# A change to a kernel

A Trainium2 kernel in raw Bass. Each change is traced through the code before it is run; then its result is given, and at the end why.

## The inputs

From the reference program:

~~~python
kernel_name = 'mk_decoder_postln_d1_seqx_r8_44c269'
~~~

The reference program's inputs, by name, type and shape:

~~~text
x: float32 [32, 64, 256]
ctx_512: float32 [32, 64, 64]
L0_attn_Wq: float32 [192, 256]
L0_attn_Wk: float32 [192, 256]
L0_attn_Wv: float32 [384, 256]
L0_attn_Wa: float32 [6, 256]
L0_attn_Wb: float32 [6, 256]
L0_attn_A_log: float32 [6]
L0_attn_dt_bias: float32 [6]
L0_attn_conv_q_w: float32 [192, 1, 4]
L0_attn_conv_k_w: float32 [192, 1, 4]
L0_attn_conv_v_w: float32 [384, 1, 4]
L0_attn_Wg: float32 [384, 256]
L0_attn_norm_w: float32 [64]
L0_attn_Wo: float32 [256, 384]
L0_xattn_q_norm_w: float32 [256]
L0_xattn_k_norm_w: float32 [64]
L0_xattn_w_out: float32 [256, 256]
L0_ffn_wa: float32 [256, 16]
L0_ffn_rg: float32 [16, 256, 128]
L0_ffn_rgb: float32 [16, 128]
L0_ffn_rw1: float32 [16, 256, 128]
L0_ffn_rb1: float32 [16, 128]
L0_ffn_rw2: float32 [16, 128, 256]
L0_ffn_rb2: float32 [16, 256]
L0_ffn_sg: float32 [2, 256, 128]
L0_ffn_sgb: float32 [2, 128]
L0_ffn_sw1: float32 [2, 256, 128]
L0_ffn_sb1: float32 [2, 128]
L0_ffn_sw2: float32 [2, 128, 256]
L0_ffn_sb2: float32 [2, 256]
~~~

## The kernel

This version passes the check below. Parts that the changes do not touch are left out, as marked.

~~~python
from contextlib import ExitStack
import numpy as np
import concourse.bass as bass
from concourse import mybir
F32 = mybir.dt.float32
BF16 = mybir.dt.bfloat16
U32 = mybir.dt.uint32
ALU = mybir.AluOpType
ACT = mybir.ActivationFunctionType
AXX = mybir.AxisListType.X
B, T, D = 32, 64, 256
NTOK = B * T
P = 128
NT = NTOK // P
KD = D // P
H, DK, DV = 6, 32, 64
HH = H // 2
KR = HH * DK
HV = H * DV
KSZ = 4
GT = 512
# ... lines 22 to 25 left out
ROWS = [KR] * 4 + [P] * 3
# ... lines 27 to 31 left out
E, SH, F = 16, 2, 128
# ... lines 33 to 37 left out
S_WEIGHT = D + 1
XG, XS, YO, GC, RB = 16, 8, 8, 2, 8
# ... lines 40 to 45 stand in the diff
C_ID = 0
C_LTRI = C_ID + P
# ... lines 48 to 51 left out
C_HM = C_HSEL + 32
# ... lines 53 to 100 left out
W_GB = W_NORM + 1
W_B1 = W_GB + NE
NCOL = W_B1 + NE
def at(count):
    return count + HEAD
# ... lines 106 to 112 left out
def build(nc, xt_d, x_d, ctx_d, consts_d, row_d, col_d, wc_d, wg_d, wo_d, wout_d, wa_d, wexp_d, b1_d, b2_d, out_d):
    with ExitStack() as ctx:
# ... lines 115 to 121 left out
        def dma_sem(name):
            return ctx.enter_context(nc.semaphore(name))
# ... lines 124 to 130 left out
        inverse_dr = nc.dram_tensor("inverse_dr", [2, B, NB, BL, H * BL], F32, kind="Internal").ap()
# ... lines 132 to 134 left out
        idb = sb("idb", P, BF16)
        negb = sb("negb", 2 * T, BF16)
        xT = sb("xT", KD * NTOK)
        xn = sb("xn", NT * D)
        arena = sb("arena", 4 * NTOK)
# ... lines 140 to 158 left out
        work = sb("work", 12 * 1024)
        ident = consts[:, C_ID:C_ID + P]
        tmask = consts[:, C_TM:C_TM + T]
        ps = ctx.enter_context(nc.psum_tensor("ps", [P, 8, 512], F32))
        x3 = xn[:].rearrange("p (n d) -> p n d", d=D)
# ... lines 164 to 174 left out
        rq_tab = small[:, 7 * NT * H:7 * NT * H + NT]
        s_cst = dma_sem("weights_and_constants_in")
        s_wg = dma_sem("gate_weights_in")
# ... lines 178 to 184 stand in the diff
        s_att_in = [dma_sem(f"attention_in{b}") for b in range(2)]
        s_cpl_in = dma_sem("couplings_in")
        s_nn_in = dma_sem("inverses_in")
# ... lines 188 to 211 left out
        BANK = [0, 1, 2, 3, 0, 1, 2]
        taps = colp[:, W_TAP:W_TAP + NCH * KSZ].rearrange("p (j k) -> p j k", k=KSZ)
# ... lines 214 to 221 stand in the diff
        s_dmm = counted("pe", "decay_sums_ready")
        s_kmm = counted("pe", "products_ready")
# ... lines 224 to 226 left out
        s_dg = counted("act", "diagonal_blocks_staged")
        rb_flat = xT[:, 0:H * BL * BL]
        rb = rb_flat.rearrange("p (i h t) -> p h i t", h=H, i=BL)
        nb_flat = xT[:, H * BL * BL:2 * H * BL * BL]
        nb = nb_flat.rearrange("p (i h t) -> p h i t", h=H, i=BL)
        nt_flat = arena[:, 4608:6144]
        tmp = arena[:, 7680:8064].rearrange("p (h n) -> p h n", h=H)
        s_inv = counted("dve", "inversion_step")
        zsel = consts[:, C_HM:C_HM + 2]
        qsel = consts[:, C_HM + 2:C_HM + 4]
        grouped = "p (m h c) -> p m h c"
        att = arena[:, 3072:6144].rearrange("p (u m h t) -> p u m h t", u=2, m=GP, h=H)
        cpl = work[:, 5120:6656].rearrange(grouped, m=GP, h=H)
# ... lines 240 to 247 stand in the diff
        xr = work[:, 10496:11008].rearrange("p (u c) -> p u c", u=2)
# ... lines 249 to 257 stand in the diff
        s_sgr = counted("pool", "gate_scaled")
        s_np = counted("pool", "upper_inverse_spread")
        s_mp = counted("pe", "merge_pe_step")
# ... lines 261 to 268 stand in the diff
            return at(LARGE_KEPT * g + step)
        def of_dve(g, step):
            return at(RIGHT_READY * g + step)
# ... lines 272 to 283 left out
        s_bn = counted("dve", "layernorm_stats_step")
        s_sd = counted("act", "layernorm_scale_step")
        s_rsd = counted("dve", "last_layernorm_scale_ready")
        s_x1 = counted("dve", "first_layernorm_done")
        s_rq = counted("dve", "query_square_mean_ready")
        kx = xT[:, 3072:4096].rearrange("p (u f y g r z c) -> p u f y g r z c", u=2, f=2, y=2, g=2, r=2, z=2)
        def key_block(n):
            flat = arena[:, n * 512:(n + 1) * 512] if n < 6 else work[:, (n - 6) * 512:(n - 5) * 512]
            return flat
# ... lines 293 to 329 left out
        s_ke = counted("act", "softmax_key_blocks_ready")
# ... lines 331 to 431 left out
        def _(sp):
# ... lines 433 to 443 left out
            sp.dma_start(x3, x_d.rearrange("(n p) d -> p n d", p=P)).then_inc(s_xn, 16)
# ... lines 445 to 452 left out
            sp.dma_start(slots_dr[:, S_DEST:S_DEST + 2].rearrange("(j p) c -> p j c", p=P).bitcast(U32),
# ... lines 454 to 467 stand in the diff
                                 ).then_inc(s_blk_in, 16)
            for n in range(NT):
                store_matrices(n)
                if 10 <= n < 10 + NB:
                    load_blocks(0, B // 2, [n - 10])
            load_blocks(B // 2, B, range(NB))
            def load_attention(g):
                if g >= 2:
                    sp.wait_ge(s_o, at(GP * (g - 1)))
                sp.dma_start(att[:, g % 2].rearrange("p m h t -> p m (h t)"),
                             mats_dr[GP * g:GP * (g + 1), :, 0:H * T].rearrange("n p c -> p n c")).then_inc(s_att_in[g % 2], 16)
            def load_couplings(g):
                if g >= 1:
                    sp.wait_ge(s_mp, of_pe(g - 1, LARGE_COUPLED))
                sp.dma_start(cpl.rearrange("p m h t -> p m (h t)"),
# ... lines 483 to 521 stand in the diff
            sp.dma_start(wab[:].rearrange("p (k e) -> p k e", k=KD),
# ... lines 523 to 553 left out
        def _(pe):
# ... lines 555 to 629 left out
            def sum_decays(n):
# ... lines 631 to 636 left out
                pe.matmul(ps[:, u, 0:H * T], idb[:], over(negb[:, 0:T], 1, H), start=False, stop=True).then_inc(s_dmm, 1)
            def multiply_keys(n):
# ... lines 639 to 641 left out
                for f in range(2):
                    for s in range(2):
                        c = n * P + 64 * s
                        for h in range(HH):
                            rows = slice(DK * h, DK * h + DK)
                            mm = pe.matmul(ps[64 * s:64 * s + 64, 2 + HH * u + h, 4 * T * f:4 * T * f + 2 * T],
                                           arena[rows, (2 + f) * NTOK + c:(2 + f) * NTOK + c + T], qk[rows, f, :, c:c + T],
# ... lines 649 to 659 left out
            def turn_keys(n):
                pe.wait_ge(s_kx, at(2 * n + 2))
                if n >= 2:
                    pe.wait_ge(s_ke, at(n - 1))
# ... lines 664 to 670 stand in the diff
                turn_keys(n)
# ... lines 672 to 681 stand in the diff
                    for h in range(H):
                        for r, rows in enumerate(quarters):
                            c = 32 * (r % 2)
                            mm = pe.matmul(ps[rows, 4, (m * H + h) * BL:(m * H + h + 1) * BL], cpl[rows, m, h, c:c + 32],
                                           lower_n[rows, m, h, 0:BL], start=True, stop=True)
                mm.then_inc(s_mp, 1)
            def correct_small(g):
# ... lines 689 to 706 stand in the diff
                for a in range(2):
                    for m in range(2):
# ... lines 709 to 735 stand in the diff
                for h in range(H):
                    for s in range(2):
                        r = slice(64 * s, 64 * s + 64)
                        mm = pe.matmul(ps[r, 0, h * DV:(h + 1) * DV], r64[r, g % 2, n % GP, h, :],
                                       vt[r, n * HV + h * DV:n * HV + (h + 1) * DV], start=True, stop=True)
                mm.then_inc(s_w0, 1)
            def attend(n):
                g = n // GP
# ... lines 744 to 747 left out
                for h in range(H):
                    for s in range(2):
                        r = slice(64 * s, 64 * s + 64)
                        mm = pe.matmul(ps[r, 1, h * DV:(h + 1) * DV], att[r, g % 2, n % GP, h, :],
# ... lines 752 to 760 left out
            def project(n):
                pe.wait_ge(s_ote, at(n + 1))
                if n >= 1:
                    pe.wait_ge(s_xr, at(n))
# ... lines 765 to 772 stand in the diff
                if i + 1 < NT:
                    solve(i + 1)
                if 2 <= i < NT + 2:
                    project(i - 2)
# ... lines 777 to 784 stand in the diff
                if n >= 1:
# ... lines 786 to 791 left out
            def score(n):
# ... lines 793 to 795 left out
                for r in range(4):
                    pe.matmul(ps[:, r, 0:4 * T], idb[:], over(causb, 1, 4), start=True, stop=False)
                for f in range(2):
                    for s in range(2):
                        q = slice(64 * s, 64 * s + 64)
                        for r in range(4):
                            rows = slice(32 * r, 32 * r + 32)
                            mm = pe.matmul(ps[q, r, f * P:(f + 1) * P], qT[rows, n % 2, f, q], keys_of(n, f, s, rows),
# ... lines 804 to 943 left out
            def next_experts(j):
                _, found = nc.values_load_multi_w_load_instructions(
# ... lines 946 to 973 left out
        def _(act):
            start_counts(act, "act")
            act.wait_ge(s_cst, 64)
            def keep_gates(g):
                for m in range(SPG):
# ... lines 979 to 981 left out
                    act.activation(ab[:, bass.ds(n * 2 * H, 2 * H)], ps[:, 4 + m % 2, HV:NGATE],
                                   ACT.Copy).then_inc(s_gev, 1)
            def first_tap(g, j):
                act.wait_ge(s_proj, at(NCH * g + j + 1))
                act.wait_ge(s_silu, at(bank_free(j, g)))
                act.activation(ybuf[0:ROWS[j], BANK[j], :], ps[0:ROWS[j], BANK[j], :], ACT.Copy,
                               scale=taps[0:ROWS[j], j, KSZ - 1:KSZ]).then_inc(s_tap0, 1)
# ... lines 989 to 996 left out
            def keep_squares(g):
                act.wait_ge(s_ss, at(g + 1))
                act.wait_ge(s_sst, at(g))
                act.activation(ssb, ps[:, 7, :], ACT.Copy).then_inc(s_ssev, 1)
            def keep_values(g, j):
                act.wait_ge(s_vtr, at(3 * g + j + 1))
                act.activation(
                    vt[:, bass.ds(SPG * HV * g, SPG * HV)].rearrange("p (m c) -> p m c", m=SPG)[:, :, j * P:(j + 1) * P],
                    ps[:, 6, :].rearrange("p (m c) -> p m c", m=SPG), ACT.Copy).then_inc(s_vev, 1)
# ... lines 1006 to 1018 left out
            act.wait_ge(s_zero, at(2))
            act.wait_ge(s_kd, at(2))
            act.activation(rk, rk, ACT.Sqrt, bias=eps, scale=1.0 / CKV).then_inc(s_ka, 1)
# ... lines 1022 to 1042 left out
            act.activation(a_t, a_t, ACT.Exp, scale=-1.0).then_inc(s_gk, 1)
            act.activation(b_t, ab3[:, :, H:2 * H], ACT.Exp, scale=-1.0).then_inc(s_gk, 1)
            act.activation(rowp[:, R_ALOG:R_ALOG + H], rowp[:, R_ALOG:R_ALOG + H], ACT.Exp).then_inc(s_gk, 1)
            act.wait_ge(s_gk, at(1))
            act.activation(a_t, a_t, ACT.Ln, bias=1.0).then_inc(s_gk, 1)
            act.wait_ge(s_gd, at(5))
            act.activation(nk3, n23[:, :, H:2 * H], ACT.Ln).then_inc(s_gk, 1)
            act.activation(rq3, n23[:, :, 0:H], ACT.Ln, scale=float(DK)).then_inc(s_gk, 1)
            act.wait_ge(s_gk, at(6))
            act.activation(tab(T_NK), tab(T_NK), ACT.Exp, scale=0.5).then_inc(s_gk, 1)
            act.activation(tab(T_RQ), tab(T_RQ), ACT.Exp, scale=-0.5).then_inc(s_gk, 1)
            def decay_factors(n):
                act.wait_ge(s_dmm, at(n + 1))
                if n >= 2:
                    act.wait_ge(s_mat, at(n - 1))
# ... lines 1058 to 1067 stand in the diff
                    decay_factors(n + 1)
                stage_diagonal(n)
            act.wait_ge(s_zero, at(3))
            act.wait_ge(s_mat, at(NT))
            act.wait_ge(s_kp, at(16))
            def spread_keys(n):
                if n >= 2:
                    act.wait_ge(s_kt, at(n - 1))
                heads = krope[:, n * CKV:(n + 1) * CKV].rearrange("p (f g c) -> p f g c", f=2, g=2)
                for z in range(2):
# ... lines 1078 to 1092 stand in the diff
                if g >= 2:
                    act.wait_ge(s_w0, at(GP * (g - 1)))
                act.activation(r64[:, g % 2, :, :, 0:32], upper_n, ACT.Copy, scale=qsel[:, 0:1]).then_inc(s_ma, 1)
# ... lines 1096 to 1103 stand in the diff
            def square_heads(n):
                act.wait_ge(s_og, at(n + 1))
# ... lines 1106 to 1108 left out
            def head_scales(n):
                act.wait_ge(s_ms, at(n + 1))
                act.activation(ms[:, n % 2, :], ms[:, n % 2, :], ACT.Ln, bias=eps, scale=1.0 / DV).then_inc(s_rms, 1)
# ... lines 1112 to 1114 left out
                act.activation(rs[:, n % 2, :], ms[:, n % 2, :], ACT.Exp, scale=-0.5).then_inc(s_rms, 1)
            def keep_heads(n):
                act.wait_ge(s_ot, at(n + 1))
                if n >= 2:
                    act.wait_ge(s_xo, at(n - 1))
# ... lines 1120 to 1133 stand in the diff
                if 0 <= i < NT:
                    square_heads(i)
# ... lines 1136 to 1141 left out
                g, k = divmod(i + 5, GP)
                if g < NGP and k == 0:
                    keep_small(g)
                if g < NGP and k == 1:
# ... lines 1146 to 1151 stand in the diff
                    act.wait_ge(s_sc, at(n - 1))
                act.activation(qT[:, n % 2].rearrange("p f n -> p (f n)"), turned_in[:, 0:D], ACT.Copy).then_inc(s_qe, 1)
            def exponentials(n):
                act.wait_ge(s_sub, at(n + 1))
                row = prob[:, n % 2].rearrange("p r h k -> p (r h k)")
                act.activation(row, row, ACT.Exp, scale=rq_tab[:, n:n + 1]).then_inc(s_exp, 1)
            def keep_exponentials(n):
                for f in range(2):
# ... lines 1160 to 1162 left out
                    act.activation(probT[:, n % 2, f, :], ps[:, 5, :], ACT.Copy).then_inc(s_pte, 1)
            def invert_sums(n):
# ... lines 1165 to 1167 left out
                act.activation(rsum[:, n % 2, :], attended[:, D:2 * D], ACT.Ln).then_inc(s_ln, 1)
                act.wait_ge(s_ln, at(n + 1))
                act.activation(rsum[:, n % 2, :], rsum[:, n % 2, :], ACT.Exp, scale=-1.0).then_inc(s_rr2, 1)
            def second_scale(n):
# ... lines 1172 to 1174 left out
                act.activation(rs2[:, n % 2, :], mv2[:, n % 2, 1:2], ACT.Ln, bias=eps).then_inc(s_r2, 1)
                act.wait_ge(s_r2, at(2 * n + 1))
                act.activation(rs2[:, n % 2, :], rs2[:, n % 2, :], ACT.Exp, scale=-0.5).then_inc(s_r2, 1)
            def keep_tokens(n):
                act.wait_ge(s_x2t, at(n + 1))
# ... lines 1180 to 1186 stand in the diff
            act.wait_ge(s_rqa, at(2))
            for i in range(NT + 3):
# ... lines 1189 to 1201 left out
            act.activation(elog_flat, logits, ACT.Exp, scale=-1.0).then_inc(s_el, 1)
            def keep_weights(g):
                act.wait_ge(s_lgt, at(g + 1))
                act.activation(combT[:, g * GT:(g + 1) * GT], ps[:, 4 + g, :], ACT.Copy).then_inc(s_lt, 1)
            def stage_rows(m):
                act.activation(xst[:, 4 * m:4 * m + 4, :, 0:D], over(x3[:, 4 * m:4 * m + 4, :], 2, 2), ACT.Copy).then_inc(s_xst, 1)
# ... lines 1208 to 1210 left out
            for g in range(NG):
                for e in range(SH):
# ... lines 1213 to 1216 left out
                    act.activation(hbuf[:, e, :], ps[:, e, :], ACT.Gelu,
                                   bias=colp[:, E + e + W_GB:E + e + W_GB + 1]).then_inc(s_ge, 1)
# ... lines 1219 to 1223 left out
            def keep_rows(j):
                act.wait_ge(s_xgt, at(j + 1))
                act.wait_ge(s_hh, at(j - 1))
                act.activation(xgT[:, j % 2].rearrange("p k n -> p (k n)"), ps[:, j % 2, 0:D], ACT.Copy).then_inc(s_xge, 1)
# ... lines 1228 to 1231 left out
            def keep_products(j):
                act.wait_ge(s_yt, at(j + 1))
                act.wait_ge(s_yo, at(j - 1))
                act.activation(yTb[:, j % 2, :], ps[:, 4 + j % 2, 0:P], ACT.Copy).then_inc(s_yte, 1)
# ... lines 1236 to 1245 left out
            def last_deviations(c):
                act.wait_ge(s_bn, at(2 * NT + 2 * GC * (c + 1)))
                act.activation(sd3[:, c, :], mv3[:, c, :, 1], ACT.Sqrt, bias=eps).then_inc(s_sd, 1)
            def last_rows(c):
                act.wait_ge(s_nb, at(c + 1))
                for t in range(GC):
                    n = GC * c + t
                    act.activation(ob[:, n, :], x3[:, n, :], ACT.Identity, scale=ri3[:, c, t:t + 1],
                                   bias=nb3[:, c, t:t + 1]).then_inc(s_ob, 1)
# ... lines 1255 to 1260 left out
        def _(dve):
# ... lines 1262 to 1267 left out
            dve.tensor_copy(idb[:], ident).then_inc(s_idb, 1)
            dve.tensor_copy(negb[:], consts[:, C_NEG:C_NEG + 2 * T]).then_inc(s_idb, 1)
# ... lines 1270 to 1292 left out
            dve.memset(eps, 1e-5).then_inc(s_zero, 1)
            dve.memset(eps16, HD * 1e-5).then_inc(s_zero, 1)
# ... lines 1295 to 1326 left out
            dve.reciprocal(c_t, c_t).then_inc(s_gd, 1)
# ... lines 1328 to 1344 stand in the diff
            dve.wait_ge(s_kmm, at(NT))
            dve.memset(nb_flat, 0.0).then_inc(s_inv, 1)
            dve.wait_ge(s_inv, at(1))
# ... lines 1348 to 1353 stand in the diff
                prod = tmp[:, :, 0:t * w].rearrange("p h (i c) -> p h i c", i=t)
                dve.wait_ge(s_inv, at(2 + 2 * k))
                dve.tensor_tensor(prod, over(rb[:, :, 0:t, t], 3, w), over(nb[:, :, t, t:BL], 2, t), ALU.mult).then_inc(s_inv, 1)
                dve.wait_ge(s_inv, at(3 + 2 * k))
                dve.tensor_tensor(nb[:, :, 0:t, t:BL], nb[:, :, 0:t, t:BL], prod, ALU.subtract).then_inc(s_inv, 1)
# ... lines 1359 to 1390 stand in the diff
                part = sg[:, n * HV:(n + 1) * HV]
                dve.tensor_tensor(part, ps[:, 1, 0:HV], part, ALU.mult).then_inc(s_og, 1)
# ... lines 1393 to 1398 left out
            def add_residual(n):
# ... lines 1400 to 1402 left out
                dve.tensor_tensor(xr[:, n % 2, :], ps[:, 3, 0:D], x3[:, n, :], ALU.add).then_inc(s_xr, 1)
            def row_moments(n):
# ... lines 1405 to 1423 stand in the diff
                if 2 <= i < NT + 2:
# ... lines 1425 to 1431 left out
                g, k = divmod(i + 5, GP)
# ... lines 1433 to 1441 stand in the diff
                dve.wait_ge(s_mx, at(n + 1))
                if n >= 2:
                    dve.wait_ge(s_pt, at(2 * (n - 1)))
                dve.tensor_tensor(prob[:, n % 2], scores, over(mxs[:, n % 2], 3, T), ALU.subtract).then_inc(s_sub, 1)
# ... lines 1446 to 1451 left out
            def add_softmax(n):
                dve.wait_ge(s_xp, at(n + 1))
                row = x3[:, n, :]
# ... lines 1455 to 1460 left out
                dve.bn_aggr(mv2[:, n % 2, :], bn2[:, n % 2, :]).then_inc(s_bn2, 1)
            def second_norm(n):
                dve.wait_ge(s_r2, at(2 * n + 2))
                row = x3[:, n, :]
                dve.tensor_scalar(row, row, mv2[:, n % 2, 0:1], rs2[:, n % 2, :], ALU.subtract, ALU.mult).then_inc(s_x2, 1)
# ... lines 1466 to 1549 left out
            def next_biases(j):
                _, found = nc.values_load_multi_w_load_instructions(
# ... lines 1552 to 1612 left out
        def _(pool):
# ... lines 1614 to 1617 left out
            def square_channels(g):
                for j in range(4):
                    pool.wait_ge(s_silu, at(NCH * g + j + 1))
                    pool.wait_ge(s_ss, at(g))
                    src = arena[0:KR, bass.ds(g * GT + j * NTOK, GT)]
                    pool.tensor_tensor(sqs[0:KR, j, :], src, src, ALU.mult).then_inc(s_sq, 1)
# ... lines 1624 to 1667 left out
            def scale_values(n):
                part = vt[:, n * HV:(n + 1) * HV].rearrange("p (h t) -> p h t", h=H)
                pool.tensor_tensor(part, part, over(small[:, n * H + T_NK * NT * H:n * H + T_NK * NT * H + H], 2, DV),
                                   ALU.mult).then_inc(s_vs, 1)
            def scale_gate(n):
                part = sg[:, n * HV:(n + 1) * HV].rearrange("p (h t) -> p h t", h=H)
                pool.tensor_tensor(part, part, over(small[:, n * H + T_RQ * NT * H:n * H + T_RQ * NT * H + H], 2, DV),
                                   ALU.mult).then_inc(s_sgr, 1)
            def norm_heads(n):
                pool.wait_ge(s_rms, at(2 * n + 2))
                part = sg[:, n * HV:(n + 1) * HV].rearrange("p (h t) -> p h t", h=H)
                pool.tensor_tensor(part, part, over(rs[:, n % 2, :], 2, DV), ALU.mult).then_inc(s_og2, 1)
            def spread_upper(g):
                pool.wait_ge(s_nn_in, 32 * (g + 1))
                if g >= 1:
                    pool.wait_ge(s_ma, of_act(g - 1, LEFT_READY))
                    pool.wait_ge(s_md, of_dve(g - 1, RIGHT_READY))
                pool.tensor_tensor(upper_n.rearrange("p m h (z c) -> p (m h) z c", z=2),
                                   over(nn[:, 0].rearrange("p m h c -> p (m h) c"), 2, 2),
                                   over(over(zsel, 1, GP * H), 3, BL), ALU.mult).then_inc(s_np, 1)
            for n in range(NT // 2):
                scale_values(n)
            pool.wait_ge(s_inv, at(2 * BL))
# ... lines 1691 to 1694 left out
            scale_gate(0)
# ... lines 1696 to 1705 stand in the diff
            def rotate_queries(n):
# ... lines 1707 to 1709 left out
                row = x3[:, n, :]
# ... lines 1711 to 1801 left out
~~~

## The check

Each version is built for the chip and then run in the instruction-level simulator with its race detector on. The run must end, and the outputs must be finite and agree with the reference within bounds. A version can fail by a data race, a semaphore race, a deadlock, NaN or inf, wrong values, a read of memory that it has not written, or a refusal by the build. The simulator fills memory that was never written with NaN and refuses most reads of bytes that still belong to an earlier tile.

## Change 1, to the kernel above

~~~diff
--- before.py
+++ after.py
@@ -40,6 +40,7 @@
 BL = 16
 NB = T // BL
 GP = 4
+ST = 4
 NGP = NT // GP
 HEAD = 16
 NEG = -1e30
@@ -178,7 +179,7 @@
         s_wo = dma_sem("out_weights_in")
         s_xt = [dma_sem(f"xt_in{g}") for g in range(NG)]
         s_xn = dma_sem("x_and_context_in")
-        s_mat_out = [dma_sem(f"matrices_and_blocks_out{u}") for u in range(2)]
+        s_mat_out = [dma_sem(f"matrices_and_blocks_out{u}") for u in range(ST)]
         s_blk_in = dma_sem("blocks_in")
         s_inv_out = [dma_sem(f"inverse_out{k}") for k in range(2)]
         s_out = [dma_sem(f"out_done{u}") for u in range(2)]
@@ -214,8 +215,8 @@
         def bank_free(j, g):
             return NCH * g + (j - 4 if j >= 4 else min(j + 4, 6 if j < 3 else 3) - NCH if j < 3 else 3 - NCH) + 1
         qk = arena[:].rearrange("p (w f n) -> p f w n", w=2, f=2)
-        mats = work[:, 5120:6656].rearrange("p (u w h t) -> p u w h t", u=2, w=2, h=H)
-        diag = work[:, 6656:7424].rearrange("p (u k c) -> p u k c", u=2, k=NB)
+        mats = work[:, 0:3072].rearrange("p (u w h t) -> p u w h t", u=ST, w=2, h=H)
+        diag = work[:, 3072:4608].rearrange("p (u k c) -> p u k c", u=ST, k=NB)
         gst = work[:, 7424:8192].rearrange("p (u h t) -> p u h t", u=2, h=H)
         est = work[:, 8192:8960].rearrange("p (u h t) -> p u h t", u=2, h=H)
         s_gst = counted("pool", "decays_spread")
@@ -240,8 +241,8 @@
         nn = work[:, 7424:8192].rearrange("p (f m h c) -> p f m h c", f=2, m=GP, h=H)
         lower_n = work[:, 8192:8960].rearrange(grouped, m=GP, h=H)
         upper_n = xT[:, 3072:3840].rearrange(grouped, m=GP, h=H)
-        cs = work[:, 6656:7424].rearrange(grouped, m=GP, h=H)
-        cl = arena[:, 6144:7680].rearrange(grouped, m=GP, h=H)
+        cs = work[:, 6656:7040].rearrange(grouped, m=GP, h=H)
+        cl = arena[:, 6144:6912].rearrange(grouped, m=GP, h=H)
         r64 = xT[:, 0:3072].rearrange("p (u m h c) -> p u m h c", u=2, m=GP, h=H)
         osq = work[:, 8960:9728].rearrange("p (u c) -> p u c", u=2)
         ogT = work[:, 9728:10496].rearrange("p (u k n) -> p u k n", u=2, k=3)
@@ -249,9 +250,9 @@
         ms = work[:, 11352:11364].rearrange("p (u c) -> p u c", u=2)
         rs = work[:, 11364:11376].rearrange("p (u c) -> p u c", u=2)
         bn = work[:, 11376:11388].rearrange("p (u c) -> p u c", u=2)
-        mv = work[:, 11388:11392].rearrange("p (u c) -> p u c", u=2)
+        mv = work[:, 11008:11040].rearrange("p (n c) -> p n c", n=NT)
         sd = work[:, 11392:11394].rearrange("p (u c) -> p u c", u=2)
-        rsd = work[:, 11394:11396].rearrange("p (u c) -> p u c", u=2)
+        rsd = work[:, 11040:11056]
         eps = work[:, 11396:11397]
         s_zero = counted("dve", "constants_and_padding_ready")
         s_vs = counted("pool", "values_scaled")
@@ -261,8 +262,8 @@
         s_ma = counted("act", "merge_act_step")
         s_md = counted("dve", "merge_dve_step")
         SMALL_COUPLED, SMALL_CORRECTED, LARGE_COUPLED, LARGE_CORRECTED = 1, 2, 4, 6
-        SMALL_KEPT, LEFT_READY, LARGE_KEPT = 1, 2, 4
-        LOWER_SPREAD, LOWER_READY, UPPER_READY, RIGHT_READY = 2, 3, 4, 6
+        LOWER_SPREAD, SMALL_KEPT, LEFT_READY, LARGE_KEPT = 2, 3, 4, 6
+        LOWER_READY, UPPER_READY, RIGHT_READY = 1, 2, 4
         def of_pe(g, step):
             return at(LARGE_CORRECTED * g + step)
         def of_act(g, step):
@@ -454,14 +455,14 @@
                          spare_i[:].rearrange("p (j c) -> p j c", c=2)).then_inc(s_zero_in, 16)
             columns = blocks_dr.rearrange("n (s k i) (g c) -> k g (n s) i c", s=2, k=NB, g=NB)
             def store_matrices(n):
-                u = n % 2
+                u = n % ST
                 sp.wait_ge(s_mat, at(n + 1))
                 sp.dma_start(mats_dr[n], mats[:, u].rearrange("p w h t -> p (w h t)")).then_inc(s_mat_out[u], 16)
                 sp.wait_ge(s_dg, at(n + 1))
                 sp.dma_start(blocks_dr[n], diag[:, u].rearrange("p k c -> p (k c)")).then_inc(s_mat_out[u], 16)
             def load_blocks(b0, b1, some):
-                for u in range(2):
-                    sp.wait_ge(s_mat_out[u], 32 * (b1 // 4))
+                for u in range(ST):
+                    sp.wait_ge(s_mat_out[u], 32 * (b1 // (2 * ST)))
                 for k in some:
                     p0 = B * k
                     sp.dma_start(rb_flat[p0 + b0:p0 + b1].rearrange("p (i c) -> p i c", i=BL), columns[k, k, b0:b1]
@@ -483,39 +484,35 @@
                              mats_dr[GP * g:GP * (g + 1), :, H * T:].rearrange("n p c -> p n c")).then_inc(s_cpl_in, 16)
             def load_inverses(g):
                 if g >= 1:
-                    sp.wait_ge(s_md, of_dve(g - 1, LOWER_SPREAD))
+                    sp.wait_ge(s_ma, of_act(g - 1, LOWER_SPREAD))
                     sp.wait_ge(s_np, at(g))
                 for f in (1, 0):
                     sp.dma_start(nn[:, f].rearrange("p m h c -> p m (h c)"),
                                  inverse_dr[f, 2 * GP * g:2 * GP * (g + 1)].rearrange("(n s) k i c -> (s k i) n c", s=2)
                                  ).then_inc(s_nn_in, 16)
-            for u in range(2):
-                sp.wait_ge(s_mat_out[u], 32 * (NT // 2))
             load_couplings(0)
             load_attention(0)
             for z in range(2):
                 sp.dma_start(vdup[64 * z:64 * z + 64].rearrange("p n s c -> p (n s) c"),
                              ctx_d.rearrange("(b k) c -> k b c", c=CKV, k=T)).then_inc(s_vin, 16)
             def store_inverses(f, k, src):
+                b0, b1 = ((0, 2 * GP), (2 * GP, B))[k]
                 for j in range(NB):
-                    b0 = k * B // 2
-                    sp.dma_start(inverse_dr[f, b0:b0 + B // 2, j].rearrange("b i c -> b (i c)"),
-                                 src[B * j + b0:B * j + b0 + B // 2]).then_inc(s_inv_out[k], 16)
+                    sp.dma_start(inverse_dr[f, b0:b1, j].rearrange("b i c -> b (i c)"),
+                                 src[B * j + b0:B * j + b1]).then_inc(s_inv_out[k], 16)
             sp.wait_ge(s_inv, at(2 * BL))
             store_inverses(0, 0, nb_flat)
             sp.wait_ge(s_inv, at(2 * BL + 1))
             store_inverses(1, 0, nt_flat)
+            sp.wait_ge(s_inv_out[0], 16 * 2 * NB)
+            load_inverses(0)
             for f, src in enumerate((nb_flat, nt_flat)):
                 store_inverses(f, 1, src)
-            sp.wait_ge(s_inv_out[0], 16 * 2 * NB)
-            load_inverses(0)
             sp.wait_ge(s_inv_out[1], 16 * 2 * NB)
-            load_attention(1)
             for g in range(1, NGP):
                 load_inverses(g)
                 load_couplings(g)
-                if g + 1 < NGP:
-                    load_attention(g + 1)
+                load_attention(g)
             sp.wait_ge(s_ot, at(NT))
             sp.wait_ge(s_xr, at(NT))
             sp.dma_start(wsh, wexp_d[E:NE].rearrange("e p c -> p e c")).then_inc(s_rw, 16)
@@ -664,7 +661,7 @@
                 for f in range(2):
                     for y in range(2):
                         c = 2 * P * f + P * y
-                        mm = pe.transpose(ps[:, 6 + n % 2, c:c + P],
+                        mm = pe.transpose(ps[:, n % 2, c:c + P],
                                           kx[:, n % 2, f, y].rearrange("p g r z c -> p (g r z c)"), ident)
                 mm.then_inc(s_kt, 1)
             for n in range(NT):
@@ -672,10 +669,13 @@
             pe.wait_ge(s_ke, at(NT))
             pe.wait_ge(s_pw, at(1))
             pe.wait_ge(s_zero, at(4))
+            def keep_clock(bank, k):
+                for _ in range(k):
+                    pe.matmul(ps[:, bank, 3 * P:4 * P], idb[:], negb[:], start=True, stop=True)
             quarters = [slice(32 * r, 32 * r + 32) for r in range(4)]
             def couple_small(g):
                 pe.wait_ge(s_cpl_in, 16 * (g + 1))
-                pe.wait_ge(s_md, of_dve(g, LOWER_SPREAD))
+                pe.wait_ge(s_ma, of_act(g, LOWER_SPREAD))
                 if g >= 1:
                     pe.wait_ge(s_ma, of_act(g - 1, LARGE_KEPT))
                 for m in range(GP):
@@ -689,18 +689,19 @@
                 pe.wait_ge(s_ma, of_act(g, SMALL_KEPT))
                 pe.wait_ge(s_np, at(g + 1))
                 if g >= 1:
-                    pe.wait_ge(s_md, of_dve(g - 1, RIGHT_READY))
+                    pe.wait_ge(s_md, of_dve(g - 1, UPPER_READY))
                 for m in range(GP):
                     for h in range(H):
                         for r in (0, 2):
                             rows = quarters[r]
-                            pe.matmul(ps[rows, 6, (m * H + h) * BL:(m * H + h + 1) * BL], upper_n[rows, m, h, :],
-                                      cs[rows, m, h, 0:BL], start=True, stop=True)
+                            pe.matmul(ps[rows, 4, (m * H + h) * BL:(m * H + h + 1) * BL], upper_n[rows, m, h, :],
+                                      cs[rows, m, h, :], start=True, stop=True)
+                keep_clock(4, 8)
                 for m in range(GP):
                     for h in range(H):
-                        for rows in quarters:
-                            mm = pe.matmul(ps[rows, 5, (m * H + h) * BL:(m * H + h + 1) * BL], cs[rows, m, h, :],
-                                           upper_n[rows, m, h, BL:2 * BL], start=True, stop=True)
+                        for r, rows in enumerate(quarters):
+                            mm = pe.matmul(ps[32 * r:32 * r + BL, 5, (m * H + h) * BL:(m * H + h + 1) * BL],
+                                           cs[rows, m, h, :], upper_n[rows, m, h, BL:2 * BL], start=True, stop=True)
                 mm.then_inc(s_mp, 1)
             def couple_large(g):
                 pe.wait_ge(s_md, of_dve(g, LOWER_READY))
@@ -709,27 +710,31 @@
                         for h in range(H):
                             for s in range(2):
                                 rows = quarters[2 * s]
-                                mm = pe.matmul(ps[64 * s:64 * s + 64, 4 + 3 * a, (m * H + h) * 32:(m * H + h + 1) * 32],
-                                               cpl[rows, 2 * a + m, h, :], lower_n[rows, 2 * a + m, h, :],
+                                mm = pe.matmul(ps[quarters[2 * s + 1], 7 - 3 * a, (m * H + h) * 32:(m * H + h + 1) * 32],
+                                               cpl[rows, 2 * a + m, h, 32:64], lower_n[rows, 2 * a + m, h, :],
                                                start=True, stop=True)
+                    keep_clock(7 - 3 * a, 4)
                     mm.then_inc(s_mp, 1)
-            def correct_large(g):
+            def correct_large(g, a):
                 pe.wait_ge(s_md, of_dve(g, UPPER_READY))
-                for a in range(2):
-                    pe.wait_ge(s_ma, of_act(g, LARGE_KEPT - 1 + a))
-                    for m in range(2):
-                        for h in range(H):
-                            for s in range(2):
-                                rows = quarters[2 * s + 1]
-                                mm = pe.matmul(ps[64 * s:64 * s + 64, 5 + a, (m * H + h) * 32:(m * H + h + 1) * 32],
-                                               cl[rows, 2 * a + m, h, :], upper_n[rows, 2 * a + m, h, :],
-                                               start=True, stop=True)
-                    mm.then_inc(s_mp, 1)
-            merge = [couple_small, correct_small, couple_large, correct_large]
+                pe.wait_ge(s_ma, of_act(g, LARGE_KEPT - 1 + a))
+                if a == 1:
+                    pe.wait_ge(s_md, of_dve(g, RIGHT_READY - 1))
+                elif g >= 1:
+                    pe.wait_ge(s_md, of_dve(g - 1, RIGHT_READY))
+                keep_clock(6, 4)
+                for m in range(2):
+                    for h in range(H):
+                        for s in range(2):
+                            rows = quarters[2 * s + 1]
+                            mm = pe.matmul(ps[quarters[2 * s], 6, (m * H + h) * 32:(m * H + h + 1) * 32],
+                                           cl[rows, 2 * a + m, h, :], upper_n[rows, 2 * a + m, h, :],
+                                           start=True, stop=True)
+                mm.then_inc(s_mp, 1)
             def solve(n):
                 g = n // GP
                 pe.wait_ge(s_ma, of_act(g, LEFT_READY))
-                pe.wait_ge(s_md, of_dve(g, RIGHT_READY))
+                pe.wait_ge(s_md, of_dve(g, RIGHT_READY - 1 + n % GP // 2))
                 pe.wait_ge(s_vs, at(n + 1))
                 if n >= 1:
                     pe.wait_ge(s_w, at(n))
@@ -765,8 +770,15 @@
                 for k in range(3):
                     mm = pe.matmul(ps[:, 3, 0:D], ogT[:, n % 2, k, :], wo3[:, k, :], start=(k == 0), stop=(k == 2))
                 mm.then_inc(s_xo, 1)
-            for work_of in merge:
-                work_of(0)
+            pe.wait_ge(s_inv, at(2 * BL))
+            keep_clock(3, 120)
+            couple_small(0)
+            keep_clock(3, 16)
+            correct_small(0)
+            keep_clock(3, 16)
+            couple_large(0)
+            keep_clock(3, 16)
+            correct_large(0, 0)
             for i in range(-1, NT + 2):
                 if 0 <= i < NT:
                     attend(i)
@@ -777,8 +789,16 @@
                 if 1 <= i < NT + 1:
                     turn_heads(i - 1)
                 g, k = divmod(i + 5, GP)
-                if g < NGP:
-                    merge[k](g)
+                if k == 0 and g <= NGP:
+                    correct_large(g - 1, 1)
+                if k == 0 and g < NGP:
+                    couple_small(g)
+                if k == 1 and g < NGP:
+                    correct_small(g)
+                if k == 2 and g < NGP:
+                    couple_large(g)
+                if k == 3 and g < NGP:
+                    correct_large(g, 0)
             pe.wait_ge(s_xr, at(NT))
             def turn_queries(n):
                 pe.wait_ge(s_qr, at(4 * n + 4))
@@ -1058,10 +1078,10 @@
                 act.activation(est[:, n % 2].rearrange("p h t -> p (h t)"), ps[:, n % 2, 0:H * T], ACT.Exp).then_inc(s_e, 1)
             def stage_diagonal(n):
                 act.wait_ge(s_mat, at(n + 1))
-                if n >= 2:
-                    act.wait_ge(s_mat_out[n % 2], 32 * (n // 2))
-                act.activation(diag[:, n % 2].rearrange("p k (h t) -> p h k t", h=H),
-                               mats[:, n % 2, 1].rearrange("p h (k t) -> p h k t", k=NB), ACT.Copy).then_inc(s_dg, 1)
+                if n >= ST:
+                    act.wait_ge(s_mat_out[n % ST], 32 * (n // ST))
+                act.activation(diag[:, n % ST].rearrange("p k (h t) -> p h k t", h=H),
+                               mats[:, n % ST, 1].rearrange("p h (k t) -> p h k t", k=NB), ACT.Copy).then_inc(s_dg, 1)
             decay_factors(0)
             for n in range(NT):
                 if n + 1 < NT:
@@ -1078,15 +1098,25 @@
                     act.activation(kx[:, n % 2, :, z, :, :, z, :], over(heads, 3, 2), ACT.Copy).then_inc(s_kx, 1)
             def keep_key_block(n):
                 act.wait_ge(s_kt, at(n + 1))
-                act.activation(key_block(n), ps[:, 6 + n % 2, :], ACT.Copy).then_inc(s_ke, 1)
+                if n == 6:
+                    for u in range(ST):
+                        act.wait_ge(s_mat_out[u], 32 * (NT // ST))
+                act.activation(key_block(n), ps[:, n % 2, :], ACT.Copy).then_inc(s_ke, 1)
             spread_keys(0)
             for n in range(NT):
                 if n + 1 < NT:
                     spread_keys(n + 1)
                 keep_key_block(n)
+            def spread_lower(g):
+                act.wait_ge(s_nn_in, 32 * (g + 1))
+                if g >= 1:
+                    act.wait_ge(s_mp, of_pe(g - 1, LARGE_COUPLED))
+                for z in range(2):
+                    act.activation(lower_n[:, :, :, BL * z:BL * (z + 1)], nn[:, 1], ACT.Copy,
+                                   scale=zsel[:, z:z + 1]).then_inc(s_ma, 1)
             def keep_small(g):
                 act.wait_ge(s_mp, of_pe(g, SMALL_COUPLED))
-                act.activation(cs[:, :, :, 0:BL], ps[:, 4, 0:GP * H * BL].rearrange(grouped, m=GP, h=H), ACT.Copy,
+                act.activation(cs, ps[:, 4, 0:GP * H * BL].rearrange(grouped, m=GP, h=H), ACT.Copy,
                                scale=zsel[:, 1:2]).then_inc(s_ma, 1)
             def first_columns(g):
                 act.wait_ge(s_md, of_dve(g, UPPER_READY))
@@ -1096,8 +1126,8 @@
             def keep_large(g):
                 for a in range(2):
                     act.wait_ge(s_mp, of_pe(g, LARGE_COUPLED - 1 + a))
-                    act.activation(cl[:, 2 * a:2 * a + 2, :, 0:32],
-                                   ps[:, 4 + 3 * a, 0:2 * H * 32].rearrange(grouped, m=2, h=H), ACT.Copy).then_inc(s_ma, 1)
+                    act.activation(cl[:, 2 * a:2 * a + 2],
+                                   ps[:, 7 - 3 * a, 0:2 * H * 32].rearrange(grouped, m=2, h=H), ACT.Copy).then_inc(s_ma, 1)
             def keep_solution(n):
                 act.wait_ge(s_w0, at(n + 1))
                 act.activation(vt[:, n * HV:(n + 1) * HV], ps[:, 0, 0:HV], ACT.Copy).then_inc(s_w, 1)
@@ -1120,14 +1150,14 @@
                 act.activation(ogT[:, n % 2].rearrange("p k n -> p (k n)"), ps[:, 2, 0:3 * P], ACT.Copy).then_inc(s_ote, 1)
             def row_scales(n):
                 act.wait_ge(s_bn, at(2 * n + 2))
-                if n >= 2:
-                    act.wait_ge(s_rq, at(n - 1))
-                act.activation(sd[:, n % 2, :], mv[:, n % 2, 1:2], ACT.Ln, bias=eps).then_inc(s_sd, 1)
+                act.activation(sd[:, n % 2, :], mv[:, n, 1:2], ACT.Ln, bias=eps).then_inc(s_sd, 1)
                 act.wait_ge(s_sd, at(2 * n + 1))
-                act.activation(rsd[:, n % 2, :], sd[:, n % 2, :], ACT.Exp, scale=-0.5).then_inc(s_sd, 1)
+                act.activation(rsd[:, n:n + 1], sd[:, n % 2, :], ACT.Exp, scale=-0.5).then_inc(s_sd, 1)
+            spread_lower(0)
             keep_small(0)
             first_columns(0)
             keep_large(0)
+            spread_lower(1)
             for i in range(-1, NT + 2):
                 if i + 1 < NT:
                     keep_solution(i + 1)
@@ -1146,6 +1176,8 @@
                     first_columns(g)
                 if g < NGP and k == 2:
                     keep_large(g)
+                if g + 1 < NGP and k == 3:
+                    spread_lower(g + 1)
             def keep_queries(n):
                 act.wait_ge(s_qt, at(n + 1))
                 if n >= 2:
@@ -1180,7 +1212,7 @@
                 act.activation(x2T3[:, :, n * P:(n + 1) * P], turned_in[:, D:2 * D].rearrange("p (k n) -> p k n", k=KD),
                                ACT.Copy).then_inc(s_x2e, 1)
             keep_queries(0)
-            act.wait_ge(s_rq, at(NT))
+            act.wait_ge(s_rq, at(2))
             act.activation(rq_tab, rq_tab, ACT.Ln, bias=eps16, scale=float(HD)).then_inc(s_rqa, 1)
             act.wait_ge(s_rqa, at(1))
             act.activation(rq_tab, rq_tab, ACT.Exp, scale=-0.5).then_inc(s_rqa, 1)
@@ -1328,17 +1360,17 @@
             dve.wait_ge(s_gd, at(9))
             dve.memset(xT[:, 3072:4096], 0.0).then_inc(s_zero, 1)
             def matrices(n):
-                u = n % 2
+                u, v = n % 2, n % ST
                 dve.wait_ge(s_e, at(n + 1))
                 dve.tensor_tensor(est[:, u], est[:, u],
                                   over(small[:, n * H + T_C * NT * H:n * H + T_C * NT * H + H], 2, T), ALU.mult).then_inc(s_ec, 1)
                 dve.wait_ge(s_ec, at(n + 1))
                 dve.wait_ge(s_kmm, at(n + 1))
-                if n >= 2:
-                    dve.wait_ge(s_mat_out[u], 32 * (n // 2))
-                    dve.wait_ge(s_dg, at(n - 1))
+                if n >= ST:
+                    dve.wait_ge(s_mat_out[v], 32 * (n // ST))
+                    dve.wait_ge(s_dg, at(n - ST + 1))
                 prod = ps[:, 2 + HH * u:2 + HH * (u + 1), :].rearrange("p k (f c) -> p (k f) c", f=2)
-                dve.tensor_tensor(mats[:, u], prod[:, :, 0:2 * T].rearrange("p h (w t) -> p w h t", w=2),
+                dve.tensor_tensor(mats[:, v], prod[:, :, 0:2 * T].rearrange("p h (w t) -> p w h t", w=2),
                                   over(est[:, u], 1, 2), ALU.mult).then_inc(s_mat, 1)
             for n in range(NT):
                 matrices(n)
@@ -1348,6 +1380,7 @@
             for h in range(H):
                 ins = dve.memset(nb_flat[:, h * BL:h * BL + (H * BL + 1) * (BL - 1) + 1:H * BL + 1], 1.0)
             ins.then_inc(s_inv, 1)
+            dve.memset(ps[:, 5:7, :], 0.0).then_inc(s_zero, 1)
             dve.wait_ge(s_blk_in, 2 * 16 * NB)
             for k, t in enumerate(range(BL - 1, 0, -1)):
                 w = BL - t
@@ -1359,32 +1392,22 @@
             dve.wait_ge(s_inv, at(2 * BL))
             dve.tensor_copy(nt_flat.rearrange("p (t h i) -> p h t i", t=BL, h=H),
                             nb_flat.rearrange("p (i h t) -> p h t i", i=BL, h=H)).then_inc(s_inv, 1)
-            dve.memset(work[:, 6656:7424], 0.0)
-            dve.memset(arena[:, 6144:7680], 0.0).then_inc(s_zero, 1)
             dve.wait_ge(s_xn, 32)
-            def spread_lower(g):
-                dve.wait_ge(s_nn_in, 32 * (g + 1))
-                if g >= 1:
-                    dve.wait_ge(s_mp, of_pe(g - 1, LARGE_COUPLED))
-                for z in range(2):
-                    dve.tensor_scalar(lower_n[:, :, :, BL * z:BL * (z + 1)], nn[:, 1], zsel[:, z:z + 1], None,
-                                      ALU.mult).then_inc(s_md, 1)
             def correct_inverses(g):
                 dve.wait_ge(s_mp, of_pe(g, SMALL_CORRECTED))
                 part = lower_n[:, :, :, 0:BL]
-                dve.tensor_tensor(part, part, ps[:, 6, 0:GP * H * BL].rearrange(grouped, m=GP, h=H),
+                dve.tensor_tensor(part, part, ps[:, 4, 0:GP * H * BL].rearrange(grouped, m=GP, h=H),
                                   ALU.subtract).then_inc(s_md, 1)
                 part = upper_n[:, :, :, BL:2 * BL]
                 dve.tensor_tensor(part, part, ps[:, 5, 0:GP * H * BL].rearrange(grouped, m=GP, h=H),
                                   ALU.subtract).then_inc(s_md, 1)
-            def last_columns(g):
+            def last_columns(g, a):
                 if g >= 2:
                     dve.wait_ge(s_w0, at(GP * (g - 1)))
-                for a in range(2):
-                    dve.wait_ge(s_mp, of_pe(g, LARGE_CORRECTED - 1 + a))
-                    dve.scalar_tensor_tensor(r64[:, g % 2, 2 * a:2 * a + 2, :, 32:64], upper_n[:, 2 * a:2 * a + 2],
-                                             qsel[:, 1:2], ps[:, 5 + a, 0:2 * H * 32].rearrange(grouped, m=2, h=H),
-                                             ALU.mult, ALU.subtract).then_inc(s_md, 1)
+                dve.wait_ge(s_mp, of_pe(g, LARGE_CORRECTED - 1 + a))
+                dve.scalar_tensor_tensor(r64[:, g % 2, 2 * a:2 * a + 2, :, 32:64], upper_n[:, 2 * a:2 * a + 2],
+                                         qsel[:, 1:2], ps[:, 6, 0:2 * H * 32].rearrange(grouped, m=2, h=H),
+                                         ALU.mult, ALU.subtract).then_inc(s_md, 1)
             def gate_values(n):
                 dve.wait_ge(s_sgr, at(n + 1))
                 dve.wait_ge(s_o, at(n + 1))
@@ -1405,19 +1428,13 @@
                 dve.wait_ge(s_xr, at(n + 1))
                 dve.bn_stats(bn[:, n % 2, :], xr[:, n % 2, :]).then_inc(s_bn, 1)
                 dve.wait_ge(s_bn, at(2 * n + 1))
-                if n >= 2:
-                    dve.wait_ge(s_rq, at(n - 1))
-                dve.bn_aggr(mv[:, n % 2, :], bn[:, n % 2, :]).then_inc(s_bn, 1)
+                dve.bn_aggr(mv[:, n, :], bn[:, n % 2, :]).then_inc(s_bn, 1)
             def norm_rows(n):
                 dve.wait_ge(s_sd, at(2 * n + 2))
-                dve.tensor_scalar(x3[:, n, :], xr[:, n % 2, :], mv[:, n % 2, 0:1], rsd[:, n % 2, :],
+                dve.tensor_scalar(x3[:, n, :], xr[:, n % 2, :], mv[:, n, 0:1], rsd[:, n:n + 1],
                                   ALU.subtract, ALU.mult).then_inc(s_x1, 1)
-                dve.scalar_tensor_tensor(rq_tab[:, n:n + 1], mv[:, n % 2, 1:2], rsd[:, n % 2, :], rsd[:, n % 2, :],
-                                         ALU.mult, ALU.mult).then_inc(s_rq, 1)
-            spread_lower(0)
             correct_inverses(0)
-            last_columns(0)
-            spread_lower(1)
+            last_columns(0, 0)
             for i in range(-1, NT + 3):
                 if 0 <= i < NT:
                     gate_values(i)
@@ -1433,9 +1450,12 @@
                 if g < NGP and k == 1:
                     correct_inverses(g)
                 if g < NGP and k == 3:
-                    last_columns(g)
-                    if g + 1 < NGP:
-                        spread_lower(g + 1)
+                    last_columns(g, 0)
+                if g <= NGP and k == 0:
+                    last_columns(g - 1, 1)
+            dve.tensor_tensor(rq_tab, mv[:, :, 1], rsd, ALU.mult).then_inc(s_rq, 1)
+            dve.wait_ge(s_rq, at(1))
+            dve.tensor_tensor(rq_tab, rq_tab, rsd, ALU.mult).then_inc(s_rq, 1)
             def shift_scores(n):
                 dve.wait_ge(s_sc, at(n + 1))
                 dve.tensor_reduce(mxs[:, n % 2], scores, AXX, ALU.max).then_inc(s_mx, 1)
@@ -1696,10 +1716,10 @@
             scale_gate(1)
             for i in range(-1, NT):
                 g, k = divmod(i + 5, GP)
+                if i >= 0:
+                    norm_heads(i)
                 if g < NGP and k == 0:
                     spread_upper(g)
-                if i >= 0:
-                    norm_heads(i)
                 if 2 <= i + 2 < NT:
                     scale_gate(i + 2)
             pool.wait_ge(s_kp, at(16))
~~~

### Trace

1. The diff, in order:
   - `ST = 4` is added.
   - `s_mat_out` becomes four semaphores.
   - `mats` moves to work 0:3072 and `diag` to work 3072:4608, four slots each.
   - `cs` shrinks to work 6656:7040 and `cl` to arena 6144:6912.
   - `mv` becomes work 11008:11040 and `rsd` work 11040:11056, one entry per tile.
   - The merge step constants change.
   - SP: `store_matrices`, `load_blocks`, `load_inverses` and `store_inverses` change, and so does the load order.
   - PE: key transposes move to banks 0/1; `keep_clock` is added; merge products use banks 4, 5, 6, 7 with narrower outputs; `correct_large` is split by `a`.
   - ACT: `diag` slots, a wait at key block 6, `spread_lower`, narrower `cs`/`cl`.
   - DVE: `matrices` slots, a memset of banks 5 and 6, `last_columns` split, `rq_tab` in two operations.
   - Pool: `norm_heads` now precedes `spread_upper`.

2. Matrix slots. 4·2·6·64 = 3072 and 4·4·96 = 1536 fit their views. For n = 4, v = 0, DVE waits `s_mat_out[0]` for 32 and `s_dg` for at(1); both stores and the staging of tile 0 are done. For n = 15, v = 3, it waits for 96 and at(12), the staging of tile 11. ACT waits for the same 32·(n//4). `load_blocks(0, 16)` waits 32·(16//8) = 64, two tiles per slot, which covers tiles 0 to 7. The last waits 128, all tiles, so it stands in for the removed `NT // 2` waits before `load_couplings(0)`.

3. Do key blocks overwrite `mats`? Block 6 starts at work 0 and block 15 ends at 5120. `if n == 6` waits 32·(16//4) = 128 on all four semaphores, so the stores have finished reading. Earlier users of work 0:4608 lie partly in left-out lines; nothing printed shows a clash.

4. Key transposes in banks 0/1. ACT passes `act.wait_ge(s_mat, at(NT))` before any `spread_keys`, and PE waits `s_kx`, so the decay exponentials have read those banks. DVE zeroes banks 5 and 6 after `s_kmm` reaches NT and after its own product reads. Its `s_zero` increment is the fourth, replacing the removed one, and PE waits at(4).

5. Narrow outputs. In bank 5, `correct_small` writes rows 32r:32r+16; the other rows stay zero from the memset. In bank 6, `correct_large` writes quarters 0 and 2; quarters 1 and 3 stay zero. DVE therefore reads defined values. Bank 4 keeps `couple_small` data in quarters 1 and 3, which spoils `lower_n` there. `couple_large` reads only `quarters[2 * s]` of it, so those rows are dead. Likewise only quarters 1 and 3 of `cl` are read. Stale rows of bank 7 were filled by the whole-bank data that `keep_squares` reads and the key products.

6. Merge counts. ACT: `spread_lower` 1, 2; `keep_small` 3; `first_columns` 4; `keep_large` 5, 6. DVE: 1, 2, then 3 and 4 from the two `last_columns`. PE: 1, 2, 3, 4, 5, 6. At i = -1, divmod(4, 4) = (1, 0), so PE runs `correct_large(0, 1)` before `couple_small(1)`, and DVE runs `last_columns(0, 1)`. For g = 4, k = 0, `g <= NGP` finishes group 3 at i = 11. `solve(0)` waits DVE step 3 and `solve(2)` step 4. The orders agree.

7. Is there a cycle through SP or Pool? `load_inverses(1)` needs `LOWER_SPREAD` of group 0 and `s_np` at(1), both before the loop. `load_attention(2)` waits at(4), met by `attend(3)`; `load_inverses(3)` behind it is needed by `spread_lower(3)` at i = 6. Pool's `norm_heads(3)` before `spread_upper(2)` needs `attend(3)`; PE's `correct_small(2)` comes at i = 4, after `turn_heads(3)`. No cycle appears.

8. Inverse stores. Part 0 has batches 0:8, part 1 has 8:32. Each receives 2·4 DMAs, 128 counts. `load_inverses(0)` reads 0:8. `r64` slot 1 overlays `nb_flat`, but group 1 begins after `s_inv_out[1]`. `att` slot 1 overlays `nt_flat`, and `load_attention(1)` also follows that wait.

9. Normalisation tables. `norm_rows` waits `s_sd` at 2n+2, so all `mv` and `rsd` entries precede `rq_tab`; the second multiply waits `s_rq` at(1), ACT at(2). Removed `s_rq` waits guarded two-slot reuse that is gone. `sd` is ACT's alone. Whether 11008:11056 is free is settled by left-out lines.

10. `keep_clock(bank, k)` writes all 128 partitions, columns 384:512 of a bank.
    - Bank 3, 120 trips: after `s_inv` at 32, so earlier DVE reads are over.
    - Bank 4 in `correct_small`: after `SMALL_KEPT`, before the increment of `SMALL_CORRECTED`; no reader is admitted.
    - Bank 6 in `correct_large`: after DVE's previous read was waited for, before its increment.

11. `couple_large` is different. For a = 0 the real products go to bank 7, `mm` is the last of them, then come `keep_clock(7 - 3 * a, 4)` and `mm.then_inc(s_mp, 1)`. Does the increment sit on the last clock product? The helper does not return or rebind `mm`; its matmuls are separate instructions emitted after `mm`. So `s_mp` rises when the last real product completes, with four full-width matmuls into bank 7 still to run.

12. Who is released? ACT's `keep_large` waits `of_pe(g, LARGE_COUPLED - 1 + a)`, for g = 0, a = 0 the value at(3), then reads `ps[:, 7 - 3 * a, 0:2 * H * 32]`, bank 7 columns 0:384 on all partitions. The clock products write columns 384:512 of that bank and all four quadrants. The bytes are disjoint, but the Trainium skill, on its PSUM page, says that two engines on one bank and quadrant collide even at disjoint columns, and that the increment must follow the accesses being guarded. No semaphore places those four matmuls before ACT's read. The same holds for a = 1 in bank 4.

13. Could queue order close it? PE runs matmuls in order, but ACT is a different engine and `s_mp` is its only gate here. The four products take on the order of 200 ns or more after `mm`, while ACT, having finished `first_columns` or still in it, may start at once. Nothing orders the pair, and it recurs for all four groups.

14. Weighing. Slot counts, merge counts and overlays close on the printed lines. The one unordered pair is the clock matmuls in `couple_large` against ACT's `keep_large`, first met in group 0 at bank 7. A byte-only detector would not see it, and the values would stay right; one that also watches PSUM banks would. The forecast is a data race of the bank-conflict kind.

Verdict before the run: it fails with a data race (chance of passing: 40 in 100).

### Result

The version failed with a data race.

~~~text
PsumBankConflict: PSUM bank conflict (core 0): Activation READ(ps) and the earlier PE WRITE(ps) both use PSUM bank 7, partitions 0-31, and nothing orders them: the earlier instruction is PE instruction #884 and engine Activation is only synchronized with PE instructions through #880.
Prior Instruction I-1597 :  PE Matmult out=[dt.float32@ps_set+3968:[[4096, 128], [1, 128]]] in=[dt.bfloat16@negb_set:[[128, 128], [1, 128]], dt.bfloat16@idb_set:[[128, 128], [1, 128]]] start_tensor_calc=True stop_tensor_calc=True tile_size=(128, 128) tile_position=(0, 0) 
Current Instruction I-7158 : ACT Activation wait:S[merge_pe_step]>=19 out=[dt.float32@arena_set+6144:[[8192, 128], [1, 384]]] in=[dt.float32@ps_set+3584:[[4096, 128], [1, 384]], 0, 1, 0] func=ActivationFunctionType.Copy  update:S[merge_act_step]++1
~~~

## Trying a fix

Steps 11 and 12 found this. PE #884 is the fourth clock product into bank 7, behind the last real product, #880, which carries the increment that raises `merge_pe_step` to 19. ACT's `keep_large(0)` waits only for that. The clocks must precede the signalled product.

~~~diff
--- before.py
+++ after.py
@@ -707,4 +707,5 @@
                 pe.wait_ge(s_md, of_dve(g, LOWER_READY))
                 for a in range(2):
+                    keep_clock(7 - 3 * a, 4)
                     for m in range(2):
                         for h in range(H):
@@ -714,5 +715,4 @@
                                                cpl[rows, 2 * a + m, h, 32:64], lower_n[rows, 2 * a + m, h, :],
                                                start=True, stop=True)
-                    keep_clock(7 - 3 * a, 4)
                     mm.then_inc(s_mp, 1)
             def correct_large(g, a):
~~~

The increment on the last real product now covers the clocks too, and the counts stay. Earlier readers are waited for: bank 7 through `LARGE_KEPT` of the previous group, bank 4 through `SMALL_KEPT` and `LOWER_READY`. Real products start afresh in columns 0:384, so values stay. The clocks in `correct_small` and `correct_large` already precede their signalled products. What remains is a later fault hidden by this stop, in the split merge or the tables at work 11008:11056. Chance of passing: 77 in 100.

The patched version passed the check.

The run confirms that moving `keep_clock` ahead of the products clears the report and that nothing later in the simulated program fails; the patched version was not run on a chip. The patch cures the fault and adds no wait. The eight clock products of each `couple_large` stay, now issued before the real products of their bank. The try says that the clocks must precede the signalled product; putting the increment on the last clock product would also have ordered the pair. The one moved line serves both values of `a`, so bank 4 is mended with bank 7, and no other printed place needs it.

## Why change 1 failed

An increment attached to a matmul vouches for that matmul and for those issued before it, since the Trainium skill's tensor engine page states that matmuls complete in program order. It says nothing of matmuls issued later. Before the change nothing stood between the last real product and its increment, so the waiter was behind every write of that step to the bank.

A chip would be exposed too. The skill's PSUM page reports that a TensorE write and a ScalarE read overlapping in one bank and quadrant raise `PSUM_COLLISION`, disjoint columns included, and that colliding reads return wrong data. Whether the two overlap in time on a chip is not run.

The trace in hindsight. Steps 11 and 12 decided it, and they hold. Step 14's remark that the values would stay right can be meant only for the simulator, since colliding reads on a chip may return wrong data. Step 9 left work 11008:11056 to left-out lines. Step 3 did the same for earlier users of work 0:4608. Step 7's claim that `s_np` at(1) comes before the loop also rests on left-out lines, since the printed Pool loop begins with `spread_upper(1)`. The patched version keeps all these layouts and orders, so its pass settles those doubts for the simulator. It also keeps the bank 3, 4 and 6 clock products of step 10.

To carry over. When filler matmuls are added beside an increment attached to a saved instruction, check that the instruction carrying it is, or comes after, the last write to the bank that its waiter reads. A later write to that bank and quadrant is safe only where another wait or a barrier orders it against the read. Compare by PSUM bank and quadrant, even where columns are disjoint.
